# A change to a kernel

A Trainium2 kernel in raw Bass. Each change is traced through the code before it is run; then its result is given, and at the end why.

## The inputs

From the reference program:

~~~python
kernel_name = 'mk_gnn_ffn_d2_gnn_r8_62f190'
~~~

The reference program's inputs, by name, type and shape:

~~~text
x: float32 [6250, 256]
src: int32 [100000]
dst: int32 [100000]
edge_attr_256: float32 [100000, 256]
L0_gnn_W_f: float32 [256, 128]
L0_gnn_a_src_f: float32 [4, 32]
L0_gnn_a_dst_f: float32 [4, 32]
L0_gnn_b_f: float32 [128]
L0_gnn_W_b: float32 [256, 128]
L0_gnn_a_src_b: float32 [4, 32]
L0_gnn_a_dst_b: float32 [4, 32]
L0_gnn_b_b: float32 [128]
L0_gnn_W_fuse: float32 [256, 256]
L0_gnn_b_fuse: float32 [256]
L0_gnn_gamma: float32 [256]
L0_gnn_beta: float32 [256]
L0_gnn_run_mean: float32 [256]
L0_gnn_run_var: float32 [256]
L0_ffn_Wg: float32 [256, 8]
L0_ffn_bg: float32 [8]
L0_ffn_W1: float32 [8, 256, 512]
L0_ffn_b1: float32 [8, 512]
L0_ffn_W2: float32 [8, 512, 256]
L0_ffn_b2: float32 [8, 256]
L1_gnn_Wq: float32 [256, 256]
L1_gnn_bq: float32 [256]
L1_gnn_Wk: float32 [256, 256]
L1_gnn_bk: float32 [256]
L1_gnn_Wv: float32 [256, 256]
L1_gnn_bv: float32 [256]
L1_gnn_We: float32 [256, 256]
L1_gnn_Ws: float32 [256, 256]
L1_gnn_bs: float32 [256]
L1_ffn_W_fx: float32 [256, 512]
L1_ffn_b_fx: float32 [512]
L1_ffn_W_x: float32 [256, 512]
L1_ffn_b_x: float32 [512]
L1_ffn_W_slice: float32 [64, 64]
L1_ffn_b_slice: float32 [64]
L1_ffn_W_q: float32 [64, 64]
L1_ffn_W_k: float32 [64, 64]
L1_ffn_W_v: float32 [64, 64]
L1_ffn_W_out: float32 [512, 256]
L1_ffn_b_out: float32 [256]
L1_ffn_temperature: float32 [1, 8, 1, 1]
~~~

## The kernel

This version passes the check below. Parts that the changes do not touch are left out, as marked.

~~~python
import concourse.bass as bass
from concourse import mybir
from contextlib import ExitStack
FP32 = mybir.dt.float32
BF16 = mybir.dt.bfloat16
I32 = mybir.dt.int32
ALU = mybir.AluOpType
ACT = mybir.ActivationFunctionType
AX = mybir.AxisListType
P = 128
N, D = 6250, 256
E = 100000
NI = -(-N // P)
NG, GT = 7, 7
assert NG * GT == NI
B = 8
T = 784
EP = P * T
NBLK = T // B
LO = 64
KEYS = P * LO
H, C = 8, 32
DEN, MX = H * C, H * C + H
SW = H * C + 2 * H
TW = 136
BIG = 1.0e30
# ... lines 27 to 33 stand in the diff
SORT_W = 1024
assert EP % SORT_W == 0
class Chip:
    def semaphores(self, phase, prefix):
        made = []
        def semaphore(name):
            made.append(self.nc.alloc_semaphore(prefix + name))
            return made[-1]
        def clear():
            self.nc.clear_and_free_semaphores(made)
            self.nc.all_engine_barrier()
        phase.callback(clear)
        return semaphore
    def flag_on(self, eng):
        return eng.value_load(self.flag[0:1, 0:1], min_val=0, max_val=EP)
    def alone(self, eng):
        eng.sem_inc(self.placed, 1)
def row_bcast(v, lo, n):
# ... lines 52 to 63 left out
def over_groups(eng, prepare, step):
    prepare(0, 0)
    with eng.Fori(0, NG // 2) as i:
        for par in range(2):
            step(i * 2 + par, par, True)
    step(NG - 1, 0, False)
def turns(g, par, k):
    return (g // 2 + 1) * k if isinstance(g, int) else (g - par) * (k // 2) + k
def constants(c):
    nc = c.nc
    with ExitStack() as s:
        made = s.enter_context(nc.semaphore("const_made"))
        got = s.enter_context(nc.semaphore("x_loaded"))
# ... lines 77 to 103 left out
        def _(sp):
# ... lines 105 to 107 left out
            for p0, p1 in slices_of(0, P - 1):
                sp.dma_start(c.x[p0:p1, :], x[p0 * NI:p1 * NI, :].rearrange("(p i) d -> p (i d)", i=NI)).then_inc(got, 16)
            sp.dma_start(c.x[P - 1:P, 0:(N - full) * D],
                         x[full:N, :].rearrange("(p i) d -> p (i d)", p=1)).then_inc(got, 16)
            sp.wait_ge(got, 48)
def layer0_tables(c):
    nc, A = c.nc, c.A
    with ExitStack() as s:
        sb = lambda n, shape, dt=FP32: s.enter_context(nc.sbuf_tensor(n, shape, dt))
        sem = lambda n: s.enter_context(nc.semaphore(n))
# ... lines 118 to 129 left out
        st = [sem("t_st0"), sem("t_st1")]
# ... lines 131 to 133 left out
        def _(sp):
# ... lines 135 to 144 left out
            def step(g, par, ahead):
                sp.wait_ge(oc, (g + 1) * GT + 2)
                for d, tab in enumerate((c.t1, c.t2)):
                    sp.dma_start(tab.rearrange("(p i) w -> p (i w)", i=NI)[:, bass.ds(g * (GT * TW), GT * TW)],
                                 row[:, par, d, :, :]).then_inc(st[par], 16)
            over_groups(sp, lambda g, par: None, step)
            sp.wait_ge(st[0], 32 * (NG // 2 + 2))
            sp.wait_ge(st[1], 32 * (NG // 2 + 1))
        @block.vector
        def _(v):
            nc.vector.memset(av[:], 0.0).then_inc(zeroed, 1)
            def step(g, par, ahead):
                v.wait_ge(tr, (g + 1) * GT)
                if ahead:
                    normalize_group(c, v, w, xln, g + 1, vin, root, xr)
            over_groups(v, lambda g, par: normalize_group(c, v, w, xln, g, vin, root, xr), step)
        @block.scalar
        def _(act):
# ... lines 163 to 173 left out
            def prepare(g, par):
                root_and_copies(c, act, w, g, vin, root, tr, tc, psT, xT[:, par])
            def step(g, par, ahead):
                act.wait_ge(st[par], turns(g, par, 32))
                if ahead:
                    act.wait_ge(vin, g + 2)
                    nc.scalar.activation(w["rstd"][:], w["rstd"][:], ACT.Sqrt).then_inc(root, 1)
                for j in range(GT):
                    act.wait_ge(mm, g * GT + j + 1)
                    nc.scalar.activation(row[:, par, :, j, :], psO[j % 2][:, 0:2 * TW].rearrange("p (d w) -> p d w", d=2),
                                         ACT.Copy).then_inc(oc, 1)
                    if ahead:
                        act.wait_ge(tr, (g + 1) * GT + j + 1)
                        nc.scalar.activation(xT[:, 1 - par, :, j * P:(j + 1) * P],
                                             psT[j % 2][:, 0:2 * P].rearrange("p (k n) -> p k n", k=2), ACT.Copy).then_inc(tc, 1)
            over_groups(act, prepare, step)
        @block.tensor
        def _(pe):
# ... lines 192 to 213 left out
            def prepare(g, par):
                for j in range(GT):
                    turn(g, j)
            def step(g, par, ahead):
                pe.wait_ge(tc, (g + 1) * GT)
                for j in range(GT):
                    pe.wait_ge(oc, g * GT + j + (1 if j else 2))
                    for k in range(2):
                        last = nc.tensor.matmul(psO[j % 2][:, 0:2 * TW], xT[:, par, k, j * P:(j + 1) * P], W[:, k, :],
                                                start=(k == 0), stop=(k == 1))
                    last.then_inc(mm, 1)
                    if ahead:
                        turn(g + 1, j)
            over_groups(pe, prepare, step)
# ... lines 228 to 235 left out
    tt, ts = c.nc.vector.tensor_tensor, c.nc.vector.tensor_scalar
# ... lines 237 to 252 left out
def count_targets(c):
# ... lines 254 to 256 left out
    with ExitStack() as s:
        sb = lambda n, shape, dt=FP32: s.enter_context(nc.sbuf_tensor(n, shape, dt))
# ... lines 259 to 262 left out
        with ExitStack() as s1:
# ... lines 264 to 266 left out
            nxt = sb1("h_nxt", [P, 1], I32)
# ... lines 268 to 272 left out
            digits = sb1("h_digits", [P, 2, 2, T], I32)
            ends = sb1("h_ends", [P, 2, LO], I32)
# ... lines 275 to 355 left out
        def rank_pass(k, rec_out):
            with ExitStack() as s2:
# ... lines 358 to 367 left out
                pos = sb2("pos", [P, U, B], I32)
                row = sb2("row", [P, U, B, 4], I32)
# ... lines 370 to 477 left out
                def _(pool):
                    with when(pool):
                        with pool.Fori(0, NBLK // U) as i:
                            for u in range(U):
                                pool.wait_ge(pd, i * U + u + 1)
                                c.alone(pool)
                                for j in range(B):
                                    pool.indirect_dma_start(rec_out, bass.IndirectOffsetOnAxis(ap=pos[:, u, j:j + 1], axis=0),
# ... lines 486 to 490 left out
    tt = c.nc.vector.tensor_tensor
# ... lines 492 to 521 left out
def target_logits(c):
    nc = c.nc
    tab = c.t1
    with ExitStack() as s:
        sb = lambda n, shape, dt=FP32: s.enter_context(nc.sbuf_tensor(f"a0_{n}", shape, dt))
        sem = c.semaphores(s, "a0_")
        startn = sb("start", [P, NI], I32)
# ... lines 529 to 543 left out
        def _(pool):
            pool.wait_ge(ld, 32)
            c.alone(pool)
            for i in range(NI):
                pool.indirect_dma_start(c.st[0], bass.IndirectOffsetOnAxis(ap=startn[:, i:i + 1], axis=0),
                                        logit[:, i, :], None).then_inc(sc, 16)
            pool.wait_ge(rl, 16)
            c.alone(pool)
            pool.indirect_dma_start(first[:], None, tab, bass.IndirectOffsetOnAxis(ap=c.rec[:, 0, 0:1], axis=0)).then_inc(fg, 16)
# ... lines 553 to 568 left out
def graph_passes(c):
# ... lines 570 to 575 left out
    with ExitStack() as s:
        sb = lambda n, shape, dt=FP32: s.enter_context(nc.sbuf_tensor(f"g_{n}", shape, dt))
        sem = c.semaphores(s, "g_")
# ... lines 579 to 582 left out
        st = sb("st", [P, U, G, TW])
# ... lines 584 to 593 left out
        junk, tot, offs, ends = sb("junk", [P, P]), sb("tot", [P, 1]), sb("offs", [P, 1]), sb("ends", [P, 2, LO], I32)
        ka, kb, ta, tb = (sb(n, [P, SORT_W]) for n in ("ka", "kb", "ta", "tb"))
        coli, bits, rowi = sb("coli", [P, P], I32), sb("bits", [P, P], I32), sb("rowi", [P, 1], I32)
# ... lines 597 to 602 left out
        startn, logit, first = sb("startn", [P, NI], I32), sb("logit", [P, NI, HH]), sb("first", [P, TW])
# ... lines 604 to 607 left out
        HB, FIRST, TURNS = 6, 18, 27
        PHASES = ((1, 2, 3), (4,), (5,), (6,), (7,), (8,), (9,), (10,))
        @block.sync
        def _(sp):
# ... lines 612 to 616 left out
            for blk in range(NB):
# ... lines 618 to 622 left out
                if blk == FIRST:
# ... lines 624 to 632 left out
                if blk == FIRST + 2:
                    sp.wait_ge(ends_out, 32)
                    sp.dma_start(startn[:], c.ends[1][0][0:NI * P].rearrange("(p i) -> p i", i=NI)).then_inc(starts_in, 16)
                if blk == HALF - 2:
                    sp.wait_ge(sorted_, 1)
                    sp.dma_start(c.key_s.rearrange("(p t) -> p t", t=SORT_W),
                                 ka[0:EP // SORT_W, :].bitcast(I32)).then_inc(key_out, 16)
# ... lines 640 to 661 left out
        def _(pool):
            nc.gpsimd.iota(coli[:], [[1, P]], base=0, channel_multiplier=0)
            nc.gpsimd.iota(rowi[:], [[0, 1]], base=0, channel_multiplier=1).then_inc(places, 1)
            for blk in range(NB):
                u = blk % U
                if blk == HALF:
                    pool.wait_ge(starts_in, 32)
                    c.alone(pool)
                    for i in range(NI):
                        pool.indirect_dma_start(c.st[1], bass.IndirectOffsetOnAxis(ap=startn[:, i:i + 1], axis=0),
                                                logit[:, i, :], None).then_inc(scattered, 16)
                    pool.wait_ge(unpacked, 1)
                    c.alone(pool)
                    pool.indirect_dma_start(first[:], None, c.t2, bass.IndirectOffsetOnAxis(
                        ap=c.src_of[:, 0:1], axis=0)).then_inc(first_in, 16)
                if blk >= U:
                    pool.wait_ge(used, blk - U + 1)
                    c.alone(pool)
                for j in range(G):
                    t = (blk % HALF) * G + j
                    at_, tab = (c.rec[:, t, 1:2], c.t1) if blk < HALF else (c.dst_of[:, t:t + 1], c.t2)
                    pool.indirect_dma_start(g[:, u, j, :], None, tab, bass.IndirectOffsetOnAxis(ap=at_, axis=0)).then_inc(gat[u], 16)
        @block.vector
        def _(v):
# ... lines 686 to 723 left out
            def words_to_sort():
                as_int = ka[:].bitcast(I32)
# ... lines 726 to 789 left out
            for blk in range(NB):
# ... lines 791 to 799 left out
                elif blk == FIRST - 1:
# ... lines 801 to 807 left out
                elif blk < FIRST + len(PHASES):
                    for k in PHASES[blk - FIRST]:
# ... lines 810 to 876 left out
def order_attributes(c):
    nc, A = c.nc, c.A
    U = 2
    with ExitStack() as s:
        sb = lambda n, shape, dt=FP32: s.enter_context(nc.sbuf_tensor("o_" + n, shape, dt))
        sem = c.semaphores(s, "o_")
        idx, rows = sb("idx", [P, U, B, 4], I32), sb("rows", [P, U, B, D])
        staged, so0, so1, g0, g1, free = (sem(n) for n in ("staged", "so0", "so1", "g0", "g1", "free"))
        so, got = [so0, so1], [g0, g1]
        block = s.enter_context(nc.Block())
        @block.gpsimd
        def _(pool):
            with pool.If(c.flag_on(pool) > 0):
                with pool.Fori(0, NBLK // U) as i:
                    for u in range(U):
                        pool.wait_ge(free, i * U + u + 1)
                        c.alone(pool)
                        nc.gpsimd.tensor_copy(idx[:, u], c.rec[:, bass.ds((i * U + u) * B, B), :]).then_inc(staged, 1)
                        pool.wait_ge(staged, i * U + u + 1)
                        c.alone(pool)
                        for j in range(B):
                            pool.indirect_dma_start(rows[:, u, j, :], None, A["edge_attr_256"],
                                                    bass.IndirectOffsetOnAxis(ap=idx[:, u, j, 2:3], axis=0)).then_inc(got[u], 16)
        @block.sync
        def _(sp):
            with sp.If(c.flag_on(sp) > 0):
                sp.sem_inc(free, U)
                with sp.Fori(0, NBLK // U) as i:
                    for u in range(U):
                        sp.wait_ge(got[u], (i + 1) * (16 * B))
# ... lines 907 to 910 left out
def edge_pass(c):
# ... lines 912 to 915 left out
    with ExitStack() as s:
        sb = lambda n, shape, dt=FP32: s.enter_context(nc.sbuf_tensor(f"e1_{n}", shape, dt))
        sem = c.semaphores(s, "e1_")
        pb = lambda n: s.enter_context(nc.psum_tensor(f"e1_{n}", [P, 512], FP32))
        alike = sb("alike", [P, B], I32)
# ... lines 921 to 928 left out
        wv, before = sb("wv", [P, B, D]), sb("before", [P, D])
        st = sb("st", [P, U, B, SW])
# ... lines 931 to 940 left out
        def _(sp):
# ... lines 942 to 966 left out
            with sp.Fori(0, NBLK // U - 1) as i:
                for u in range(U):
                    sp.wait_ge(tp, (i * U + u + 1) * 4)
                    c.alone(sp)
# ... lines 971 to 976 left out
        def _(pool):
            pairs = c.q.rearrange("(r two) d -> r (two d)", two=2)
            for blk in range(NBLK):
                u = blk % U
                if blk >= U:
                    pool.wait_ge(q_used, blk - U + 1)
                    c.alone(pool)
                for m in range(B // 2):
                    t = blk * B + 2 * m
                    pool.indirect_dma_start(q[:, u, m, :], None, pairs, bass.IndirectOffsetOnAxis(
                        ap=c.q_of[:, t:t + 1], axis=0)).then_inc(gq[u], 16)
                if blk >= U:
                    pool.wait_ge(used, blk - U + 1)
                    c.alone(pool)
                for b in range(B):
                    t = blk * B + b
                    pool.indirect_dma_start(kv[:, u, b, :], None, c.kv, bass.IndirectOffsetOnAxis(
                        ap=c.rec[:, t, 1:2], axis=0)).then_inc(gkv[u][b // 4], 16)
        @block.vector
        def _(v):
# ... lines 997 to 1059 left out
            c.alone(v)
# ... lines 1061 to 1127 left out
def join_tails(c, layer, other_loads=None):
# ... lines 1129 to 1132 left out
    with ExitStack() as s:
        sb = lambda n, shape, dt=FP32: s.enter_context(nc.sbuf_tensor(f"j{layer}_{n}", shape, dt))
        sem = c.semaphores(s, f"j{layer}_")
        pb = lambda n: s.enter_context(nc.psum_tensor(f"j{layer}_{n}", [P, 512], FP32))
        nxt = sb("nxt", [P, nd], I32)
        last, opened, key, first, before = (sb(n, [P, nd]) for n in ("last", "open", "key", "first", "before"))
# ... lines 1139 to 1142 left out
        none, nth, kidx, rowof, rowto = sb("none", [P, nd]), sb("nth", [P, 1]), sb("kidx", [P, nd], I32), sb("rowof", [P, nd], I32), sb("rowto", [P, nd], I32)
# ... lines 1144 to 1166 left out
        def _(pool):
# ... lines 1168 to 1170 left out
            for d in range(nd):
                ends = c.ends[d][1].rearrange("(k a) -> k a", a=1)
                pool.indirect_dma_start(rowof[:, d:d + 1], None, ends,
                                        bass.IndirectOffsetOnAxis(ap=kidx[:, d:d + 1], axis=0)).then_inc(found, 16)
            pool.wait_ge(found, 16 * nd)
            c.alone(pool)
            for d in range(nd):
                pool.indirect_dma_start(row[:, d, :], None, states[d][0:EP + 1, :],
                                        bass.IndirectOffsetOnAxis(ap=rowof[:, d:d + 1], axis=0)).then_inc(fetched, 16)
            pool.wait_ge(joined, 1)
            c.alone(pool)
            for d in range(nd):
                pool.indirect_dma_start(states[d], bass.IndirectOffsetOnAxis(ap=rowto[:, d:d + 1], axis=0),
# ... lines 1184 to 1277 left out
def combine_directions(c):
    nc, A = c.nc, c.A
    HH, ROW = 4, P + 8
    with ExitStack() as s:
        sb = lambda n, shape, dt=FP32: s.enter_context(nc.sbuf_tensor(f"c0_{n}", shape, dt))
        sem = c.semaphores(s, "c0_")
        pb = lambda n: s.enter_context(nc.psum_tensor(f"c0_{n}", [P, 512], FP32))
        endn = sb("endn", [P, 2, NI], I32)
# ... lines 1286 to 1296 left out
        got, own_in = [sem("got0"), sem("got1")], [sem("own0"), sem("own1")]
# ... lines 1298 to 1301 left out
        def _(sp):
# ... lines 1303 to 1316 left out
            for g in range(2, NG):
                sp.wait_ge(used, g - 1)
                load_own(g, g % 2)
            sp.wait_ge(own_in[0], 32 * (NG // 2 + 1))
        @block.gpsimd
        def _(pool):
            pool.wait_ge(ends_in, 32)
            for g in range(NG):
                if g >= 2:
                    pool.wait_ge(used, g - 1)
                c.alone(pool)
                for d in range(2):
                    for j in range(GT):
                        pool.indirect_dma_start(rows[:, g % 2, d, j, :], None, c.state0[d][0:EP + 1, :],
                                                bass.IndirectOffsetOnAxis(ap=endn[:, d, g * GT + j:g * GT + j + 1], axis=0)
                                                ).then_inc(got[g % 2], 16)
        @block.vector
        def _(v):
# ... lines 1335 to 1350 left out
            def weigh(g, par):
                r, o, num_ = rows[:, par], own[:, par], num[:, par]
                best = r[:, :, :, ROW - HH:ROW]
                v.wait_ge(got[par], turns(g, par, 2 * GT * 16))
                v.wait_ge(own_in[par], turns(g, par, 32))
# ... lines 1356 to 1389 left out
            def step(g, par, ahead):
                if ahead:
                    weigh(g + 1, 1 - par)
                fuse(g)
            over_groups(v, weigh, step)
            v.drain()
        @block.scalar
        def _(act):
# ... lines 1398 to 1403 left out
            def step(g, par, ahead):
                if ahead:
                    exps(g + 1, 1 - par)
                for j in range(GT):
                    act.wait_ge(tr, g * GT + j + 1)
                    nc.scalar.activation(cT[:, :, j * P:(j + 1) * P],
                                         psT[j % 2][:, 0:2 * P].rearrange("p (k n) -> p k n", k=2), ACT.Copy).then_inc(tc, 1)
            over_groups(act, exps, step)
        @block.tensor
        def _(pe):
# ... lines 1414 to 1420 left out
            def step(g, par, ahead):
                pe.wait_ge(catd, g + 1)
                for j in range(GT):
                    if j >= 2:
                        pe.wait_ge(tc, g * GT + j - 1)
                    for k in range(2):
                        last = nc.tensor.transpose(psT[j % 2][:, k * P:(k + 1) * P], num[:, par, j, k * P:(k + 1) * P], c.ident[:])
                    last.then_inc(tr, 1)
                for j in range(GT):
                    pe.wait_ge(tc, g * GT + j + 1)
                    pe.wait_ge(fs, g * GT + (GT if j == 0 else j + 1 if j < GT - 1 else GT + 1))
                    nc.tensor.matmul(home(j), ones_row(c), beta[0:1, :], start=True, stop=False)
                    for k in range(2):
                        last = nc.tensor.matmul(home(j), cT[:, k, j * P:(j + 1) * P], wf[:, k, :],
                                                start=False, stop=(k == 1))
                    last.then_inc(mm, 1)
            over_groups(pe, lambda g, par: None, step)
# ... lines 1438 to 1459 left out
def experts(c):
# ... lines 1461 to 1463 left out
    with ExitStack() as s:
        sb = lambda n, shape, dt=FP32: s.enter_context(nc.sbuf_tensor("m_" + n, shape, dt))
        sem = c.semaphores(s, "m_")
# ... lines 1467 to 1476 left out
        hid = part(5 * D, 2 * HID).rearrange("p (u n) -> p u n", u=2)
        hT = part(9 * D, 2 * HID).rearrange("p (u k n) -> p u k n", u=2, k=HC)
        rows_out = part(13 * D, R3 * D).rearrange("p (r d) -> p r d", r=R3)
        got = part(16 * D, 8 * D).rearrange("p (r k d) -> p r k d", r=4, k=2)
        placed = sb("placed", [P, 4, D])
        stats, mv, rstd = sb("stats", [P, GT, 6]), sb("mv", [P, NI, 2]), sb("rstd", [P, NI])
        gate, rank = sb("gate", [P, GT, EXP]), sb("rank", [P, GT, EXP])
        gt, eq = sb("gt", [P, GT, EXP, EXP]), sb("eq", [P, GT, EXP, EXP])
        lower = sb("lower", [P, EXP, EXP])
        mask = [sb(f"mask{n}", [P, EXP, k * GT]) for n, k in enumerate(PARTS)]
        pref = [sb(f"pref{n}", [P, EXP, k * GT]) for n, k in enumerate(PARTS)]
        again = [sb(f"again{n}", [P, EXP, k * GT]) for n, k in enumerate(PARTS)]
        val = sb("val", [P, EXP, max(PARTS) * GT])
        top, both = sb("top", [P, max(PARTS) * GT]), sb("both", [P, max(PARTS) * GT])
        cnt, tilef, begin, base = (sb(n, [P, EXP]) for n in ("cnt", "tilef", "begin", "base"))
        tilei = sb("tilei", [P, EXP], I32)
        count_up = sb("count_up", [P, NT])
# ... lines 1494 to 1500 stand in the diff
        xtd, xtc, hd, hb, gl, htd, htc, yd, yb, fu = (sem(n) for n in (
            "xtd", "xtc", "hd", "hb", "gl", "htd", "htc", "yd", "yb", "fu"))
        sc, fg = [sem(f"sc{r}") for r in range(4)], [sem(f"fg{r}") for r in range(4)]
        lx, st = [sem(f"lx{r}") for r in range(R3)], [sem(f"st{r}") for r in range(R3)]
        block = s.enter_context(nc.Block())
        col = lambda i: c.x[:, i * D:(i + 1) * D]
        first_col = [sum(PARTS[:n]) * GT for n in range(len(PARTS) + 1)]
        part_of_tile = lambda t: max(n for n in range(len(PARTS)) if TILES[n] <= t)
        at_slot = lambda i, k: bass.IndirectOffsetOnAxis(ap=slot[:, i, k:k + 1], axis=0)
        tile_rows = lambda a, t: a[part_of_tile(t)][(t - TILES[part_of_tile(t)]) * P:(t - TILES[part_of_tile(t)] + 1) * P, :]
        part_of_col = lambda i: max(n for n in range(len(PARTS)) if first_col[n] <= i)
        of_ring = lambda n, r, size: len(range(r, n, size))
        @block.sync
        def _(sp):
            sp.dma_start(wg[:], A["L0_ffn_Wg"].rearrange("(k p) n -> p k n", p=P)).then_inc(ld, 16)
            sp.dma_start(bg[:], row_bcast(A["L0_ffn_bg"], 0, EXP)).then_inc(ld, 16)
            for e in range(EXP):
# ... lines 1518 to 1523 left out
            def load(t):
                n = part_of_tile(t)
                if t == TILES[n]:
                    for r in range(4):
                        sp.wait_ge(sc[r], 32 * of_ring(first_col[n + 1], r, 4))
# ... lines 1529 to 1531 left out
            def store(t):
                sp.wait_ge(yb, t + 1)
                sp.dma_start(tile_rows(c.ys, t), rows_out[:, t % R3, :]).then_inc(st[t % R3], 16)
            sp.wait_ge(ldw, 64 * EXP)
            sp.wait_ge(md, NG)
# ... lines 1537 to 1540 left out
                    load(t + 2)
                if t >= 3:
                    store(t - 3)
            for r in range(R3):
                sp.wait_ge(st[r], 16 * of_ring(NT, r, R3))
        @block.gpsimd
        def _(pool):
            nc.gpsimd.memset(lower[:], 1.0)
            nc.gpsimd.iota(count_up[:], [[1, NT]], base=0, channel_multiplier=0, allow_small_or_imprecise_dtypes=True)
            for n in range(len(PARTS)):
                nc.gpsimd.memset(again[n][:], 1.0)
            pool.drain()
            for n in range(len(PARTS)):
                nc.gpsimd.memset(again[n][:, :, 0:1], 0.0)
            nc.gpsimd.affine_select(out=lower[:], in_=lower[:], compare_op=ALU.is_gt, fill=0.0, base=0,
                                    pattern=[[1, EXP], [-1, EXP]], channel_multiplier=0).then_inc(lw, 1)
            for i in range(NI):
                pool.wait_ge(rowr, i + 1)
# ... lines 1559 to 1565 stand in the diff
                for i in range(first_col[n], first_col[n + 1]):
                    if i >= 4:
                        pool.wait_ge(fu, i - 3)
                        c.alone(pool)
                    for k in range(2):
                        pool.indirect_dma_start(got[:, i % 4, k, :], None, c.ys[n], at_slot(i, k)).then_inc(fg[i % 4], 16)
        @block.vector
        def _(v):
            tt, ts, copy = nc.vector.tensor_tensor, nc.vector.tensor_scalar, nc.vector.tensor_copy
            def normalize(g):
                js = range(g * GT, (g + 1) * GT)
                for j in js:
                    nc.vector.bn_stats(stats[:, j - g * GT, :], col(j))
                v.drain()
                for j in js:
                    nc.vector.bn_aggr(mv[:, j, :], stats[:, j - g * GT, :])
                v.drain()
                ts(rstd[:, g * GT:(g + 1) * GT], mv[:, g * GT:(g + 1) * GT, 1], LN_EPS, None, ALU.add).then_inc(vin, 1)
# ... lines 1584 to 1591 left out
            def choose(g):
                n = max(k for k in range(len(PARTS)) if first_col[k] <= g * GT)
                o = g * GT - first_col[n]
# ... lines 1595 to 1610 left out
            def slots(n):
                k, tiles = PARTS[n] * GT, TILES[n + 1] - TILES[n]
# ... lines 1613 to 1646 left out
                mine = slot[:, first_col[n]:first_col[n + 1], :]
# ... lines 1648 to 1650 left out
            def place(i):
                if i >= 4:
                    v.wait_ge(sc[i % 4], 32 * (i // 4))
                ts(placed[:, i % 4, :], col(i), mv[:, i, 0:1], rstd[:, i:i + 1], ALU.subtract, ALU.mult).then_inc(rowr, 1)
            def finish(i):
                v.wait_ge(fg[i % 4], 32 * (i // 4 + 1))
                tt(col(i), got[:, i % 4, 0, :], col(i), ALU.add)
                v.drain()
                tt(col(i), got[:, i % 4, 1, :], col(i), ALU.add).then_inc(fu, 1)
# ... lines 1660 to 1667 left out
            for g in range(3, NG):
                for i in range(3 * (g - 3), 3 * (g - 2)):
                    place(i)
                normalize(g)
                choose(g - 1)
            for i in range(3 * (NG - 3), first_col[1]):
                place(i)
            choose(NG - 1)
            for n in range(1, len(PARTS)):
# ... lines 1677 to 1681 left out
                    v.wait_ge(hd, t - 1)
                copy(xT[:, t % 2, :, :].rearrange("p k n -> p (k n)"), psX[t % 2][:, 0:D]).then_inc(xtc, 1)
            v.wait_ge(ldw, 64 * EXP)
            v.wait_ge(ready, len(PARTS))
            turned_rows(0)
            for t in range(NT + 2):
                if t < NT:
                    expert[t] = v.value_load(table[0:1, t:t + 1], min_val=0, max_val=EXP - 1)
                    v.wait_ge(hd, t + 1)
                    if t >= 2:
                        v.wait_ge(htd, t - 1)
                    tt(hid[:, t % 2, :], psH[t % 2][:, :], b1[:, bass.ds(expert[t] * HID, HID)], ALU.add).then_inc(hb, 1)
                if t >= 2:
                    y = t - 2
                    v.wait_ge(yd, y + 1)
                    if y >= R3:
                        v.wait_ge(st[y % R3], 16 * (y // R3))
# ... lines 1699 to 1712 stand in the diff
            for g in range(NG):
                act.wait_ge(vin, g + 1)
                nc.scalar.activation(rstd[:, g * GT:(g + 1) * GT], rstd[:, g * GT:(g + 1) * GT], ACT.Sqrt).then_inc(root, 1)
                if g >= 2:
                    act.wait_ge(gd, g - 1)
                for j in range(GT):
                    act.wait_ge(tr, g * GT + j + 1)
                    nc.scalar.activation(xTr[:, g % 2, :, j * P:(j + 1) * P],
                                         psX[j % 2][:, 0:2 * P].rearrange("p (k n) -> p k n", k=2), ACT.Copy).then_inc(tc, 1)
            for t in range(NT + 1):
                if t < NT:
                    act.wait_ge(hb, t + 1)
                    nc.scalar.activation(hid[:, t % 2, :], hid[:, t % 2, :], ACT.Gelu).then_inc(gl, 1)
                if t >= 1:
                    act.wait_ge(htd, t)
                    if t >= 3:
                        act.wait_ge(yd, t - 2)
# ... lines 1730 to 1732 left out
        def _(pe):
# ... lines 1734 to 1739 left out
            for g in range(NG):
# ... lines 1741 to 1757 left out
            for n in range(1, len(PARTS)):
# ... lines 1759 to 1767 left out
            pe.wait_ge(ready, len(PARTS))
# ... lines 1769 to 1790 left out
                    if y >= 2:
                        pe.wait_ge(yb, y - 1)
                    for k in range(HC):
                        last = mm(psY[y % 2][:, 0:D], hT[:, y % 2, k, :], w2[:, bass.ds(expert[y] * (HC * D) + k * D, D)],
                                  start=(k == 0), stop=(k == HC - 1))
                    last.then_inc(yd, 1)
                if t + 1 < NT:
                    turn_rows(t + 1)
def layer1_tables(c):
    nc, A = c.nc, c.A
    with ExitStack() as s:
        sb = lambda n, shape, dt=FP32: s.enter_context(nc.sbuf_tensor("q_" + n, shape, dt))
        sem = c.semaphores(s, "q_")
        pb = lambda n: s.enter_context(nc.psum_tensor("q_" + n, [P, 512], FP32))
        wall, ball = sb("w", [P, 2, 4 * D]), sb("b", [P, 4 * D])
        w = {"stats": sb("st", [P, GT, 6]), "mv": sb("mv", [P, GT, 2]), "rstd": sb("rs", [P, GT])}
        xln, xT = sb("xln", [P, GT, D]), sb("xT", [P, 2, 2, GT * P])
        start, slots = sb("start", [P, NI], I32), sb("slots", [P, 2, NI], I32)
# ... lines 1809 to 1814 stand in the diff
        ld, vin, root, xr, tr, tc, mm, od, rows, st0, st1 = (sem(n) for n in (
            "ld", "vin", "root", "xr", "tr", "tc", "mm", "od", "rows", "st0", "st1"))
        starts_in, counted, summed, slots_made, numbered, q_free, sc0, sc1, ends_in, turned = (sem(n) for n in (
            "starts_in", "counted", "summed", "slots_made", "numbered", "q_free", "sc0", "sc1", "ends_in", "turned"))
        sc = [sc0, sc1]
        st = [st0, st1]
        block = s.enter_context(nc.Block())
        @block.sync
        def _(sp):
            for n, (wn, bn) in enumerate((("Wq", "bq"), ("Wk", "bk"), ("Wv", "bv"), ("Ws", "bs"))):
                sp.dma_start(wall[:, :, n * D:(n + 1) * D], A["L1_gnn_" + wn].rearrange("(k p) n -> p k n", p=P)).then_inc(ld, 16)
                sp.dma_start(ball[:, n * D:(n + 1) * D], row_bcast(A["L1_gnn_" + bn], 0, D)).then_inc(ld, 16)
            sp.dma_start(start[:], c.ends[0][0][0:NI * P].rearrange("(p i) -> p i", i=NI)).then_inc(starts_in, 16)
            sp.dma_start(c.q[0:1, :], c.zrow[0:1, 0:D]).then_inc(ends_in, 16)
            sp.dma_start(c.q[2 * NI * P + 1:2 * NI * P + 2, :], c.zrow[0:1, 0:D]).then_inc(ends_in, 16)
            sp.sem_inc(st0, 16)
            sp.sem_inc(st1, 16)
            def step(g, par, ahead):
                sp.wait_ge(rows, g + 1)
                sp.dma_start(c.kv.rearrange("(p i) w -> p (i w)", i=NI)[:, bass.ds(g * (2 * GT * D), 2 * GT * D)],
                             kvrow[:, par]).then_inc(st[par], 16)
            over_groups(sp, lambda g, par: None, step)
            sp.wait_ge(st0, 16 * (NG // 2 + 2))
            sp.wait_ge(st1, 16 * (NG // 2 + 1))
            sp.wait_ge(ends_in, 32)
        @block.gpsimd
        def _(pool):
# ... lines 1842 to 1847 stand in the diff
                c.alone(pool)
                for j in range(GT):
# ... lines 1850 to 1855 stand in the diff
            pool.wait_ge(sc[(NG - 1) % 2], 2 * GT * 16 * ((NG - 1) // 2 + 1))
        @block.vector
        def _(v):
            tt, ts = nc.vector.tensor_tensor, nc.vector.tensor_scalar
            nc.vector.memset(zeros[:], 0.0)
            v.wait_ge(starts_in, 16)
            ts(some[:], start[:], EP, None, ALU.is_lt)
            v.drain()
            nc.vector.tensor_tensor_scan(rank[:], some[:], zeros[:], 0.0, ALU.add, ALU.add)
            v.drain()
            nc.vector.tensor_copy(tot[:], rank[:, NI - 1:NI]).then_inc(counted, 1)
            v.drain()
            tt(rank[:], rank[:], some[:], ALU.subtract)
            v.wait_ge(summed, 1)
            nc.vector.tensor_copy(offs[:], psN[:, 0:2])
            v.wait_ge(numbered, 1)
            v.drain()
            ts(rank[:], rank[:], offs[:, 0:1], None, ALU.add)
            ts(ids[:], ids[:], offs[:, 1:2], None, ALU.add)
            v.drain()
            tt(ids[:], ids[:], rank[:], ALU.subtract)
            v.drain()
            tt(rank[:], rank[:], ids[:], ALU.subtract)
            v.drain()
            tt(rank[:], rank[:], some[:], ALU.mult)
            v.drain()
            tt(rank[:], rank[:], ids[:], ALU.add)
            v.drain()
            ts(slots[:, 0, :], rank[:], 2.0, 2.0, ALU.mult, ALU.add)
            ts(slots[:, 1, :], rank[:], 2.0, 1.0, ALU.mult, ALU.add).then_inc(slots_made, 1)
            v.wait_ge(ld, 128)
# ... lines 1887 to 1899 stand in the diff
                    o = psO[j % 2]
                    tt(qrow[:, par, j, :], o[0][:, 0:D], ball[:, 0:D], ALU.add)
                    tt(kvrow[:, par, j, 0:D], o[0][:, D:2 * D], ball[:, D:2 * D], ALU.add)
                    tt(kvrow[:, par, j, D:2 * D], o[1][:, 0:D], ball[:, 2 * D:3 * D], ALU.add)
                    tt(srow[:, j, :], o[1][:, D:2 * D], ball[:, 3 * D:4 * D], ALU.add).then_inc(od, 1)
                v.drain()
                nc.vector.tensor_scalar(qrow[:, par], qrow[:, par], float(C) ** -0.5, None, ALU.mult).then_inc(rows, 1)
# ... lines 1907 to 1913 stand in the diff
                act.wait_ge(vin, g + 1)
                nc.scalar.activation(w["rstd"][:], w["rstd"][:], ACT.Sqrt).then_inc(root, 1)
                for j in range(GT):
                    act.wait_ge(tr, g * GT + j + 1)
                    nc.scalar.activation(xT[:, par, :, j * P:(j + 1) * P],
                                         psT[j % 2][:, 0:2 * P].rearrange("p (k n) -> p k n", k=2), ACT.Copy).then_inc(tc, 1)
            over_groups(act, root_of, lambda g, par, ahead: root_of(g + 1, 1 - par) if ahead else None)
        @block.tensor
        def _(pe):
            pe.wait_ge(counted, 1)
            nc.tensor.matmul(psN[:, 0:1], c.triT[:], tot[:], start=True, stop=True)
            nc.tensor.matmul(psN[:, 1:2], c.one[:, 0:1].to_broadcast([P, P]), tot[:], start=True, stop=True).then_inc(summed, 1)
            pe.wait_ge(turned, 1)
            def turn(g, j):
                pe.wait_ge(xr, g * GT + j + 1)
                if j >= 2:
                    pe.wait_ge(tc, g * GT + j - 1)
                for k in range(2):
                    last = nc.tensor.transpose(psT[j % 2][:, k * P:(k + 1) * P], xln[:, j, k * P:(k + 1) * P], c.ident[:])
                last.then_inc(tr, 1)
            def prepare(g, par):
                for j in range(GT):
                    turn(g, j)
            def step(g, par, ahead):
                pe.wait_ge(tc, (g + 1) * GT)
                for j in range(GT):
                    pe.wait_ge(od, g * GT + j + (1 if j else 2))
                    for n in range(2):
                        for k in range(2):
                            last = nc.tensor.matmul(psO[j % 2][n][:, :], xT[:, par, k, j * P:(j + 1) * P],
                                                    wall[:, k, n * 512:(n + 1) * 512], start=(k == 0), stop=(k == 1))
                    last.then_inc(mm, 1)
                    if ahead and j:
                        turn(g + 1, j - 1)
                if ahead:
                    turn(g + 1, GT - 1)
            pe.sem_inc(od, 2)
            over_groups(pe, prepare, step)
def reload_edges(c):
    nc = c.nc
    with ExitStack() as s:
        sb = lambda n, shape, dt=FP32: s.enter_context(nc.sbuf_tensor("r_" + n, shape, dt))
        sem = c.semaphores(s, "r_")
        opens, zeros, count = (sb(n, [P, T]) for n in ("opens", "zeros", "count"))
        prev, tot, offs = sb("prev", [P, 1], I32), sb("tot", [P, 1]), sb("offs", [P, 1])
# ... lines 1959 to 1995 left out
def slice_attention(c):
# ... lines 1997 to 1999 left out
    with ExitStack() as s:
        sb = lambda n, shape, dt=FP32: s.enter_context(nc.sbuf_tensor("f_" + n, shape, dt))
        sem = c.semaphores(s, "f_")
# ... lines 2003 to 2009 left out
        endn = sb("endn", [P, NI], I32)
# ... lines 2011 to 2079 left out
        with ExitStack() as s2:
# ... lines 2081 to 2097 left out
            def _(sp):
                sp.sem_inc(st[0], 16)
                sp.sem_inc(st[1], 16)
                def step(g, par, ahead):
                    sp.wait_ge(wrc, (g + 1) * GT)
                    sp.dma_start(c.wT[:, bass.ds(g * (SQ * GT * P), SQ * GT * P)], wtT[:, par]).then_inc(st[par], 16)
                over_groups(sp, lambda g, par: None, step)
                sp.wait_ge(st[0], 16 * (NG // 2 + 2))
                sp.wait_ge(st[1], 16 * (NG // 2 + 1))
            @block.gpsimd
            def _(pool):
                nc.gpsimd.iota(real[:], [[1, NI]], base=0, channel_multiplier=NI,
                               allow_small_or_imprecise_dtypes=True).then_inc(ri, 1)
                for g in range(NG):
                    if g >= 2:
                        pool.wait_ge(sent_used, g - 1)
                    c.alone(pool)
                    for j in range(GT):
                        pool.indirect_dma_start(sent[:, g % 2, j, :], None, c.state1[0:EP + 1, :], bass.IndirectOffsetOnAxis(
                            ap=endn[:, g * GT + j:g * GT + j + 1], axis=0)).then_inc(sent_in[g % 2], 16)
            @block.vector
            def _(v):
# ... lines 2120 to 2134 left out
                def receive(g, par):
                    v.wait_ge(sent_in[par], turns(g, par, GT * 16))
                    ts(share[:], sent[:, par, :, DEN:MX], 1e-30, None, ALU.max)
                    v.drain()
                    nc.vector.reciprocal(share[:], share[:])
                    v.drain()
                    heads = lambda a: a.rearrange("p i (h k) -> p i h k", k=C)
                    tt(heads(per[:]), heads(sent[:, par, :, 0:D]), share[:].unsqueeze(3).to_broadcast([P, GT, H, C]),
                       ALU.mult).then_inc(sent_used, 1)
                    v.drain()
                    xg = c.x[:, bass.ds(g * (GT * D), GT * D)]
                    tt(xg, xg, per[:].rearrange("p i d -> p (i d)"), ALU.add)
                    v.drain()
                def prepare(g, par):
                    receive(g, par)
                    normalize_group(c, v, w, xln[:, par], g, vin, root, xr)
                    logits(g, par)
                def step(g, par, ahead):
                    if ahead:
                        receive(g + 1, 1 - par)
                        v.wait_ge(acc, g + 1)
                        normalize_group(c, v, w, xln[:, 1 - par], g + 1, vin, root, xr)
                    v.wait_ge(exd, g + 1)
                    nc.vector.tensor_reduce(dn[:], wt[:, par].rearrange("p i (h g) -> p i h g", g=SG), AX.X, ALU.add)
                    v.drain()
                    nc.vector.reciprocal(dn[:], dn[:])
                    v.drain()
                    tt(dn[:], dn[:], real[:, bass.ds(g * GT, GT)].unsqueeze(2).to_broadcast([P, GT, SH]), ALU.mult)
                    v.drain()
                    tt(hg(wt[:, par]), hg(wt[:, par]), ih(dn[:]), ALU.mult).then_inc(wd, 1)
                    if ahead:
                        logits(g + 1, 1 - par)
                over_groups(v, prepare, step)
# ... lines 2168 to 2172 left out
            def _(act):
# ... lines 2174 to 2176 left out
                def prepare(g, par):
                    root_and_copies(c, act, w, g, vin, root, tr, tc, psT, xT)
                    exps(g, par)
                def step(g, par, ahead):
                    if ahead:
                        root_and_copies(c, act, w, g + 1, vin, root, tr, tc, psT, xT)
                    act.wait_ge(st[par], turns(g, par, 16))
                    for j in range(GT):
                        act.wait_ge(wr, g * GT + j + 1)
                        nc.scalar.activation(wtT[:, par, :, j * P:(j + 1) * P],
                                             psT[j % 2][:, :].rearrange("p (q n) -> p q n", q=SQ), ACT.Copy).then_inc(wrc, 1)
                    if ahead:
                        exps(g + 1, 1 - par)
                over_groups(act, prepare, step)
            @block.tensor
            def _(pe):
# ... lines 2193 to 2198 left out
                def prepare(g, par):
                    transposes(c, pe, xln[:, par], g, xr, tr, tc, psT)
                    for j in range(GT):
                        pe.wait_ge(tc, g * GT + j + 1)
                        pe.wait_ge(lgd, g * GT + j + (1 if j else 2))
                        for k in range(2):
                            last = mm(psL[j % 2][:, :], xT[:, k, j * P:(j + 1) * P], wc[:, k, :], start=(k == 0), stop=(k == 1))
                        last.then_inc(lg, 1)
                def step(g, par, ahead):
                    if ahead:
                        prepare(g + 1, 1 - par)
                    pe.wait_ge(wd, g + 1)
                    for j in range(GT):
                        if j >= 2:
                            pe.wait_ge(wrc, g * GT + j - 1)
                        for q in range(SQ):
                            last = nc.tensor.transpose(psT[j % 2][:, q * P:(q + 1) * P], wt[:, par, j, q * P:(q + 1) * P], c.ident[:])
                        last.then_inc(wr, 1)
                        for q in range(SQ):
                            last = mm(psS[q][:, 0:XW], wt[:, par, j, q * P:(q + 1) * P], xln[:, par, j, :], start=False, stop=False)
                    last.then_inc(acc, 1)
                    pe.wait_ge(wrc, (g + 1) * GT)
                over_groups(pe, prepare, step)
# ... lines 2222 to 2340 left out
        with ExitStack() as s4:
# ... lines 2342 to 2347 left out
            def _(sp):
# ... lines 2349 to 2357 left out
                for g in range(NG):
# ... lines 2359 to 2368 left out
                    if g + 2 < NG:
# ... lines 2370 to 2372 left out
            def _(pe):
                for g in range(NG):
# ... lines 2375 to 2384 left out
            def _(v):
                tt = nc.vector.tensor_tensor
                for g in range(NG):
                    xg = c.x[:, g * GT * D:(g + 1) * GT * D].rearrange("p (i d) -> p i d", d=D)
                    tt(xg, xg, bout[:].unsqueeze(1).to_broadcast([P, GT, D]), ALU.add)
# ... lines 2390 to 2394 left out
def build(nc, A, out):
    c = Chip()
    c.nc, c.A, c.out = nc, A, out
    dram = lambda n, shape, dt=FP32: nc.dram_tensor(n, shape, dt).ap()
    c.t1, c.t2 = dram("t1", (NI * P, TW)), dram("t2", (NI * P, TW))
    c.rec_d, c.key_s, c.first_s = dram("rec_d", (EP, 4), I32), dram("key_s", (EP,), I32), dram("first_s", (P, 1), I32)
    c.ends = [[dram(f"{w}_{k}", (KEYS,), I32) for w in ("start", "end")] for k in ("d", "s")]
    c.st = [dram(n, (EP + KEYS, 4)) for n in ("st_f", "st_b")]
    c.state0, c.state1 = [dram(n, (EP + 1 + P, TW)) for n in ("state_f", "state_b")], dram("state1", (EP + 1 + P, SW))
    c.ea_sorted = dram("ea_sorted", (EP, D))
    c.ea_tail = dram("ea_tail", (16 * T, D))
    c.wT = dram("wT", (P, SQ * NI * P))
    c.xs, c.ys = ([dram(f"{w}{n}", ((TILES[n + 1] - TILES[n]) * P, D)) for n in range(len(PARTS))] for w in ("xs", "ys"))
    c.kv, c.q = dram("kv", (NI * P, 512)), dram("q", (2 * NI * P + 2, D))
    with ExitStack() as s:
        sb = lambda n, shape, dt=FP32: s.enter_context(nc.sbuf_tensor(n, shape, dt))
        c.x = sb("x", [P, NI * D])
        c.ident, c.tri, c.triT, c.cols = (sb(n, [P, P]) for n in ("ident", "tri", "triT", "cols"))
# ... lines 2413 to 2418 stand in the diff
        layer0_tables(c)
        edges = s.enter_context(ExitStack())
        se = lambda n, shape, dt=FP32: edges.enter_context(nc.sbuf_tensor(n, shape, dt))
        c.key, c.dig, c.places = se("key", [P, 2, T], I32), se("dig", [P, 2, 2, T + B], BF16), se("places", [P, P, B], BF16)
        c.nid, c.rec, c.sep, c.ar = se("nid", [P, LO]), se("rec", [P, T, 4], I32), se("sep", [P, T]), se("ar", [P, T, 4])
        c.dst_of, c.src_of = se("dst_of", [P, T], I32), se("src_of", [P, T], I32)
        count_targets(c)
        target_logits(c)
        graph_passes(c)
        join_tails(c, 0)
        edges.close()
        combine_directions(c)
        experts(c)
        layer1_tables(c)
        edges = s.enter_context(ExitStack())
        se = lambda n, shape, dt=FP32: edges.enter_context(nc.sbuf_tensor(n, shape, dt))
        c.rec, c.sep, c.same = se("rec1", [P, T, 4], I32), se("sep1", [P, T]), se("same1", [P, T])
        c.q_of = se("q_of", [P, T], I32)
# ... lines 2437 to 2466 left out
~~~

## The check

Each version is built for the chip and then run in the instruction-level simulator with its race detector on. The run must end, and the outputs must be finite and agree with the reference within bounds. A version can fail by a data race, a semaphore race, a deadlock, NaN or inf, wrong values, a read of memory that it has not written, or a refusal by the build. The simulator fills memory that was never written with NaN and refuses most reads of bytes that still belong to an earlier tile.

## Change 1, to the kernel above

~~~diff
--- before.py
+++ after.py
@@ -27,7 +27,7 @@
 LN_EPS = BN_EPS = 1e-5
 EXP = 8
 HID = 512
-PARTS = (2, 3, 2)
+PARTS = (2, 5)
 TILES = [0]
 for _groups in PARTS:
     TILES.append(TILES[-1] + (2 * _groups * GT * P + EXP * (P - 1)) // P)
@@ -1494,7 +1494,7 @@
         cmp = sb("cmp", [P, NT, EXP])
         which = sb("which", [P, NT])
         table = sb("table", [P, NT], I32)
-        slot = sb("slot", [P, NI, 2], I32)
+        slot = c.slot
         psX, psH, psHT, psY = ([pb(f"ps{n}{k}") for k in range(2)] for n in ("X", "H", "HT", "Y"))
         ld, ldw, lw, vin, root, xr, tr, tc, gd, md, cd, off, ready, rowr = (sem(n) for n in (
             "ld", "ldw", "lw", "vin", "root", "xr", "tr", "tc", "gd", "md", "cd", "off", "ready", "rowr"))
@@ -1559,7 +1559,7 @@
                 c.alone(pool)
                 for k in range(2):
                     pool.indirect_dma_start(c.xs[part_of_col(i)], at_slot(i, k), placed[:, i % 4, :], None).then_inc(sc[i % 4], 16)
-            for n in range(len(PARTS)):
+            for n in range(len(PARTS) - 1):
                 for r in range(R3):
                     pool.wait_ge(st[r], 16 * of_ring(TILES[n + 1], r, R3))
                 c.alone(pool)
@@ -1699,14 +1699,12 @@
                     tt(rows_out[:, y % R3, :], psY[y % 2][:, 0:D], b2[:, bass.ds(expert[y] * D, D)], ALU.add).then_inc(yb, 1)
                 if t + 1 < NT:
                     turned_rows(t + 1)
-                if t < NI - first_col[1]:
-                    place(first_col[1] + t)
+                for i in range(first_col[1] + 2 * t, min(NI, first_col[1] + 2 * t + 2)):
+                    place(i)
                 for n in range(len(PARTS) - 1):
                     i = first_col[n] + t - TILES[n + 1] - 6
                     if first_col[n] <= i < first_col[n + 1]:
                         finish(i)
-            for i in range(first_col[-2], NI):
-                finish(i)
             v.drain()
         @block.scalar
         def _(act):
@@ -1809,6 +1807,10 @@
         some, rank, zeros, ids = (sb(n, [P, NI]) for n in ("some", "rank", "zeros", "ids"))
         tot, offs = sb("tot", [P, 1]), sb("offs", [P, 2])
         psN = pb("psN")
+        FIRST, RING = PARTS[0], 2
+        got = sb("got", [P, RING, GT, 2, D])
+        landed = [sem("landed0"), sem("landed1")]
+        added = sem("added")
         qrow, kvrow, srow = sb("qrow", [P, 2, GT, D]), sb("kvrow", [P, 2, GT, 2 * D]), sb("srow", [P, GT, D])
         psT = [pb("psT0"), pb("psT1")]
         psO = [[pb(f"psO{r}{n}") for n in range(2)] for r in range(2)]
@@ -1842,6 +1844,16 @@
             nc.gpsimd.iota(ids[:], [[1, NI]], base=0, channel_multiplier=NI,
                            allow_small_or_imprecise_dtypes=True).then_inc(numbered, 1)
             pool.sem_inc(q_free, 2)
+            def collect(g):
+                if g >= FIRST + RING:
+                    pool.wait_ge(added, g - FIRST - RING + 1)
+                c.alone(pool)
+                for j in range(GT):
+                    for k in range(2):
+                        pool.indirect_dma_start(got[:, g % RING, j, k, :], None, c.ys[1], bass.IndirectOffsetOnAxis(
+                            ap=c.slot[:, g * GT + j, k:k + 1], axis=0)).then_inc(landed[g % RING], 16)
+            for g in range(FIRST, FIRST + RING):
+                collect(g)
             pool.wait_ge(slots_made, 1)
             for g in range(NG):
                 pool.wait_ge(rows, g + 1)
@@ -1850,6 +1862,8 @@
                     for n in range(2):
                         pool.indirect_dma_start(c.q, bass.IndirectOffsetOnAxis(ap=slots[:, n, g * GT + j:g * GT + j + 1], axis=0),
                                                 qrow[:, g % 2, j, :], None).then_inc(sc[g % 2], 16)
+                if FIRST + RING + g < NG:
+                    collect(FIRST + RING + g)
                 if g:
                     pool.wait_ge(sc[1 - g % 2], 2 * GT * 16 * ((g - 1) // 2 + 1))
                     pool.sem_inc(q_free, 1)
@@ -1887,13 +1901,23 @@
             tt(wall[:, :, 2 * D:3 * D], wall[:, :, 2 * D:3 * D], wall[:, :, D:2 * D], ALU.subtract)
             tt(ball[:, 2 * D:3 * D], ball[:, 2 * D:3 * D], ball[:, D:2 * D], ALU.subtract).then_inc(turned, 1)
             v.drain()
+            def receive(g):
+                r = g % RING
+                xg = c.x[:, g * (GT * D):(g + 1) * (GT * D)].rearrange("p (j d) -> p j d", d=D)
+                v.wait_ge(landed[r], 2 * GT * 16 * ((g - FIRST) // RING + 1))
+                tt(xg, got[:, r, :, 0, :], xg, ALU.add)
+                v.drain()
+                tt(xg, got[:, r, :, 1, :], xg, ALU.add).then_inc(added, 1)
+                v.drain()
             def prepare(g, par):
+                if g >= FIRST:
+                    receive(g)
                 normalize_group(c, v, w, xln, g, vin, root, xr)
             def step(g, par, ahead):
                 if ahead:
                     v.wait_ge(tr, (g + 1) * GT)
                     prepare(g + 1, 1 - par)
-                v.wait_ge(st[par], turns(g, par, 16))
+                v.wait_ge(st[par], 16 * (g // 2 + 1))
                 v.wait_ge(q_free, g + 1)
                 for j in range(GT):
                     v.wait_ge(mm, g * GT + j + 1)
@@ -1907,7 +1931,9 @@
                 xg = c.x[:, bass.ds(g * (GT * D), GT * D)]
                 tt(xg, xg, srow[:].rearrange("p i d -> p (i d)"), ALU.add)
                 v.drain()
-            over_groups(v, prepare, step)
+            prepare(0, 0)
+            for g in range(NG):
+                step(g, g % 2, g + 1 < NG)
         @block.scalar
         def _(act):
             def root_of(g, par):
@@ -2413,6 +2439,7 @@
         c.identb, c.colsb = sb("identb", [P, P], BF16), sb("colsb", [P, P], BF16)
         c.zrow, c.one = sb("zrow", [P, 2 * D]), sb("one", [P, 1])
         c.tail = sb("tail", [P, SW])
+        c.slot = sb("slot", [P, NI, 2], I32)
         c.flag, c.lastkey = sb("flag", [P, 1], I32), sb("lastkey", [P, 2], I32)
         c.placed = s.enter_context(nc.semaphore("placed"))
         constants(c)
~~~

### Trace

1. The diff, hunk by hunk.
 - `PARTS` goes from (2, 3, 2) to (2, 5), which moves `TILES`, `NT`, `first_col` and the shapes of `mask`, `pref`, `again`, `val`, `top`, `both`, `xs` and `ys`.
 - `slot` in `experts` becomes `c.slot`, `[P, NI, 2]` I32.
 - The Pool gather loop in `experts` stops one part earlier, which touches `st[r]`, `fg` and `fu`.
 - Vector in `experts` places two columns per tile, and its final `finish` loop goes.
 - `layer1_tables` gains `got [P, 2, 7, 2, 256]`, `landed[0..1]` and `added`.
 - Pool there gains `collect`, called before `slots_made` and inside the group loop.
 - Vector there gains `receive`. Its loop is unrolled, and `turns` is written out.
 - `build` allocates `c.slot`.

2. Sizes. Part 0: (3584 + 1016) // 128 = 35. Part 1: (2·5·896 + 1016) // 128 = 9976 // 128 = 77. So `TILES` = [0, 35, 112], `NT` = 112, `first_col` = [0, 14, 49]. A part has 2·k·GT·P rows to place and each expert wastes at most 127, so the floor leaves room for every whole tile. `val`, `top` and `both` are sized by `max(PARTS)` = 5, that is 35 columns, which equals part 1's width.

3. Placement in `experts`. Vector does 14 columns before the tile loop, then 14 + 2t and 15 + 2t. At t=0 that is 14 and 15; at t=8, 30 and 31; at t=17, only 48, because of `min(NI, ...)`. No column is missed or repeated. Is a `placed` slot overwritten early? `place(i)` waits `sc[i % 4] >= 32 * (i // 4)`. For i=30 that is sc[2] >= 224, which is the seven columns 2, 6, .., 26 at 32 each. Column 30 cannot add to it before its own `rowr`, so the count is exact.

4. Can Sync's load of part 1 stall the ring? `load(35)` is reached at Sync's t=33 and waits for `32 * of_ring(49, r, 4)`. Vector finishes placing at t=17, and the Pool scatter loop needs only `rowr`. Vector's t=17 does not depend on tile 35, so there is no cycle.

5. `finish` for part 0 uses i = t − 41, so t=41..54 covers 0..13. Pool gathers these after all scatters and after the stores of tiles 0..34. Store 34 is at Sync's t=37 and needs `yb` 35, given by Vector at t=36. Vector reaches `finish(0)` at t=41, after that. `fg` and `fu` keep their ring of four. Columns 14..48 are finished by nobody in this phase.

6. Does `ys[1]` land before the phase ends? Pool's wait on those stores is gone, but Sync ends with `sp.wait_ge(st[r], 16 * of_ring(NT, r, R3))` for each r. The Trainium skill (DMA page) says a full completion count means the data has landed. Sync cannot leave the block before that, so the next phase reads landed rows.

7. Who writes `c.slot`? Vector writes `mine = slot[:, first_col[n]:first_col[n + 1], :]` for n=0 and 1 in `experts`, covering 0..48. The tensor lives to the end of `build`, so it is not reused between phases. The removed Pool code gathered `c.ys[n]` by `at_slot(i, k)`, so indices are relative to the part. `collect` takes `c.ys[1]` for groups 2..6, columns 14..48, exactly part 1. The lines computing `mine` are left out; the printed uses agree.

8. `landed` counts. One `collect` is 14 DMAs, 224. `receive(2)` waits landed[0] >= 224, `receive(3)` landed[1] >= 224, `receive(4)` landed[0] >= 448, `receive(5)` landed[1] >= 448, `receive(6)` landed[0] >= 672. Could group 4's DMAs fill group 2's count? `collect(4)` first waits `added >= 1`, raised only by `receive(2)` after its own wait. `collect(5)` needs 2 and `collect(6)` needs 3, raised by `receive(3)` and `receive(4)`. No mixing.

9. Slot reuse in `got`. `added` rides on the second `tt`; the first is behind a `v.drain()`. Both reads have ended when Pool refills the slot.

10. Deadlock between Pool and Vector. Pool issues groups 2 and 3, then waits `slots_made`, which needs nothing of them.
 - Pool g=0: rows 1, scatters, `collect(4)` waits added 1. Vector step(0) gives rows 1; step(1) starts with `receive(2)`, giving added 1.
 - Pool g=1: rows 2 (Vector needs q_free 2, the initial value), `collect(5)` waits added 2. Vector step(2) does `receive(3)` before `v.wait_ge(q_free, 3)`. Pool then posts q_free 3.
 - Pool g=2: rows 3, `collect(6)` waits added 3. Vector step(3) does `receive(4)`, already collected at g=0, before waiting q_free 4.
 - Step(4) receives group 5 and step(5) group 6, both issued by then. Step(6) is not `ahead`; it waits q_free 7, posted at Pool g=5.
 `tr` for these steps comes from Tensor and Scalar, which wait on Vector's earlier products only. Closed.

11. Unrolled loop. `16 * (g // 2 + 1)` against `turns`: g=0 16, g=2 32, g=5 48, g=6 64. For a loop value, (g − par)·8 + 16 gives the same. Parity is `g % 2`, matching the Fori of the other engines. `bass.ds` with a Python integer is already used for group 6 in this step. `normalize_group` with an integer above 0 is new; its body is left out.

12. Values of `c.x`. `receive` adds k=0, drains, adds k=1, drains, then `normalize_group` reads. The self-term `tt(xg, xg, srow...)` of a group comes in `step(g)`, later. No other engine writes `c.x` in this phase. Both operands are `[P, 7, 256]` fp32 in SBUF from partition 0, legal on Vector.

13. Space in `layer1_tables`. Persistent: x 50176, four squares 2048, bf16 pair 512, zrow 2048, one 4, tail 1088, slot 392, flag and lastkey 12: 56280. Phase: wall and ball 12288, w 252, xln 7168, xT 14336, start and slots 588, four rows 784, tot and offs 12, got 57344, qrow 14336, kvrow 28672, srow 7168: 142948. Total 199228 against about 212,800 usable. PSUM is seven banks as before. It fits.

14. Space elsewhere. `c.slot` adds 392 bytes to every other phase. In `experts` the slot moves, `val`, `top` and `both` add 560, and `cmp`, `count_up`, `which` and `table` give back 308. Those totals cannot be formed from the printed lines, so a nearly full phase could be refused.

15. Weighing. The riskiest new access is Pool refilling `got[:, g % RING]` in `collect(4)`, closed by `pool.wait_ge(added, g - FIRST - RING + 1)`. The cross-phase read of `ys[1]` is closed by Sync's final `st[r]` waits. No printed line gives a fault. What remains is unseen space in other phases and unseen part-dependent code, so the forecast is a pass.

Verdict before the run: it passes the check (chance of passing: 80 in 100).

### Result

The version passed the check. It also gave the right result on a Trainium2 chip.

## Why change 1 passed

A near version deadlocked:

~~~text
DeadlockException: Deadlock detected!
simulate(): machine quiescent with 6 timeline(s) still parked — deadlock:
  Core 0: DVE waits for PE, PE waits for SP, SP waits for PL, PL waits for DVE.
  The program has branches, so an instruction said to be still to come may never run.
  Core 0: DVE is stuck at I-16068 (EventSemaphore, just before kernel.py:1683): m_xtd (Sem133) is 35 and must be >= 36. PE I-21386 (Matmult, kernel.py:1763) would add 1, but comes 2 instructions after I-21384, where PE is stuck; 76 more instructions would add to it.
[cut]
~~~

From that version to this one:

~~~diff
--- before.py
+++ after.py
@@ -1700,6 +1700,6 @@
                 if t + 1 < NT:
                     turned_rows(t + 1)
-                if t < NI - first_col[1]:
-                    place(first_col[1] + t)
+                for i in range(first_col[1] + 2 * t, min(NI, first_col[1] + 2 * t + 2)):
+                    place(i)
                 for n in range(len(PARTS) - 1):
                     i = first_col[n] + t - TILES[n + 1] - 6
~~~

The change makes part 1 hold columns 14 to 48 and tiles 35 to 111. `load(35)` waits `sc[r] >= 32 * of_ring(first_col[n + 1], r, 4)`, which means all 49 columns are scattered. Pool scatters column 48 only after Vector raises `rowr` for it.

In the near version, `place(first_col[1] + t)` reaches column 48 at t=34. The same trip runs `turned_rows(t + 1)`, tile 35, first. The message shows that wait: `m_xtd` is 35 and must be at least 36. Its ring matches the code: Vector waits for Tensor's turned tile, Tensor for Sync's load, Sync for Pool's scatters, and Pool for the row that Vector would place a few lines later. The message does not print the Tensor, Sync and Pool semaphores, so those links are read from the code.

Two columns per trip, `for i in range(first_col[1] + 2 * t, min(NI, first_col[1] + 2 * t + 2))`, place column 48 at t=17, well before that wait. With `PARTS = (2, 3, 2)` one per trip sufficed: part 1 ended at column 34, placed at t=20, and part 2's column 48, placed at t=34, was not needed for tile 35, but for `finish(0)` at t=41 (Pool gathers after all scatters) and for tile 84.

The trace in hindsight. The forecast was right. Step 4 decided it: it ties `load(35)` to all 49 scatters and closes with the last `place` at t=17.

Step 13 is false: "got 57344". `[P, 2, 7, 2, 256]` fp32 is 28672 bytes per partition, so the phase is 114276, not "142948", and the total 170556, not "199228"; it fits either way.

Step 15 ranked the `got` refill as riskiest; the near run shows the placement rate was the tighter point.

Steps 7, 11 and 14 rested on left-out lines: the making of `mine`, the body of `normalize_group` with an integer group, and space in other phases. The pass settles that the build accepted the space and that the values agree.

To carry over. When work split into parts is regrouped, recount on which trip the producer issues the last item of a part, and check that it precedes, in the same engine's order, the first wait that depends on that whole part.
